# A change to a kernel

A Trainium2 kernel in Tile. Each change is traced through the code before it is run; then its result is given, and at the end why.

## The inputs

From the reference program:

~~~python
kernel_name = 'mk_macaron_d1_jaxref_r4_7a335f'
~~~

The reference program's inputs, by name, type and shape:

~~~text
L0_attn_x: float32 [8, 1024, 256]
L0_attn_qkv_w: float32 [768, 256]
L0_attn_qkv_b: float32 [768]
L0_attn_out_w: float32 [256, 256]
L0_attn_out_b: float32 [256]
L0_attn_gate_w: float32 [256, 256]
L0_attn_gate_b: float32 [256]
L0_attn_pos_bias: float32 [40, 16]
L0_attn_scale_embed: float32 [40, 16]
L0_attn_if_gain: float32 [16]
L0_ffn_W_r: float32 [256, 256]
L0_ffn_W_k: float32 [256, 256]
L0_ffn_W_v: float32 [256, 256]
L0_ffn_mu_r: float32 [256]
L0_ffn_mu_k: float32 [256]
~~~

## The kernel

This version passes the check below. Lines that stand in the diff are not repeated here, as marked.

~~~python
from contextlib import ExitStack
import concourse.bass as bass
import concourse.tile as tile
from concourse import mybir
from concourse._compat import with_exitstack
from concourse.masks import make_identity
F32 = mybir.dt.float32
F32R = mybir.dt.float32r
I32 = mybir.dt.int32
AF = mybir.ActivationFunctionType
ALU = mybir.AluOpType
AX = mybir.AxisListType
PSUM = bass.MemoryType.PSUM
DRAM = bass.MemoryType.DRAM
B, N, C, H, HD = 8, 1024, 256, 16, 16
NT = N // 128
NCH = B * N // 256
LW = 32
# ... lines 19 to 27 stand in the diff
FARG = [(0, 2), (2, 5), (5, 7)]
EPS = 1e-5
RSQRT_SEED = float(0x5F3759DF)
ROW = 1024
SKEW = ROW + 16
BLK = 32 * SKEW
PADF = 512
# ... lines 35 to 43 stand in the diff
def macaron(ctx: ExitStack, tc: tile.TileContext, x, wffn, watt, wo, cols, rows, pbias, se, mask, out):
    nc = tc.nc
    pool = lambda name, bufs, **k: ctx.enter_context(tc.tile_pool(name=name, bufs=bufs, **k))
    const = pool("const", 1)
    dram = pool("dram", 1, space=DRAM)
    ident = const.tile([128, 128], F32, name="ident")
    make_identity(nc, ident)
    w_f = const.tile([128, 3, 2, 256], F32, name="w_f")
    wr, wk, wv = w_f[:, 0], w_f[:, 1], w_f[:, 2]
    col = const.tile([128, 14], F32, name="col")
    mu_r, mu_k, b_q, b_k, b_g, gain, slot = (col[:, 2 * i : 2 * i + 2] for i in range(7))
    wot = const.tile([128, 2, 256], F32, name="wot")
    row = const.tile([128, 2, 256], F32, name="row")
    bv, bo = row[:, 0], row[:, 1]
    bias = const.tile([128, NO * 16], F32, name="bias")
    msk = const.tile([128, 3, NO], F32, name="msk")
    wa_hi = const.tile([128, 4, 2, 256], F32R, name="wa_hi")
# ... lines 61 to 114 stand in the diff
                ident.rearrange("p (q h d) -> p h q d", q=4, h=2),
                AX.X,
                ALU.add,
# ... lines 118 to 127 stand in the diff
                    se_f.unsqueeze(2).to_broadcast([128, NO, 4]),
# ... lines 129 to 508 stand in the diff
    import numpy as np
    heads = np.arange(H)
    perm = np.concatenate([np.arange(16 * h, 16 * h + 16) for h in np.concatenate([heads[0::2], heads[1::2]])])
    a = {k[3:]: np.asarray(v) for k, v in i.items()}
    qkv_w, qkv_b = a["attn_qkv_w"], a["attn_qkv_b"]
    col = lambda v: v.reshape(2, 128).T
    half = lambda v: [col(v)[:, 0], col(v)[:, 1]]
    arr = {}
    arr["x"] = a["attn_x"].reshape(B * N, C)
    arr["wffn"] = np.stack([a["ffn_W_r"].T, a["ffn_W_k"].T, a["ffn_W_v"].T])
    arr["watt"] = np.stack([qkv_w[:256].T, qkv_w[256:512].T, qkv_w[512:][perm].T, a["attn_gate_w"][perm].T])
    arr["wo"] = a["attn_out_w"][:, perm].T
    arr["cols"] = np.stack(
        half(a["ffn_mu_r"])
        + half(a["ffn_mu_k"])
        + half(qkv_b[:256])
        + half(qkv_b[256:512])
        + half(a["attn_gate_b"][perm])
        + half(np.repeat(a["attn_if_gain"], HD)[perm])
        + [np.float32(np.arange(128) % 4 < 2), np.float32(np.arange(128) % 4 >= 2)],
        axis=1,
    )
    arr["rows"] = np.stack([qkv_b[512:][perm], a["attn_out_b"]])
    offs = sorted(ORDER)
    idx = np.array([offs.index(o) for o in ORDER])
    pb = a["attn_pos_bias"][idx]
    arr["pbias"] = pb.reshape(NO, 8, 2).transpose(0, 2, 1).reshape(1, -1)
    arr["se"] = a["attn_scale_embed"][idx].T
    pos = np.arange(384).reshape(3, 128, 1)
    arr["mask"] = np.where(pos >= np.array(ORDER), 0.0, -1e30).astype(np.float32)
    return {k: np.ascontiguousarray(arr[k]) for k in _INS}
def kernel(**inputs):
    import numpy as _np
    import concourse.bacc as _bacc
    import concourse.tile as _tile
    from concourse import mybir as _mybir
    from concourse.bass_utils import run_bass_kernel_spmd as _run
    laid = _layout(inputs)
    nc = _bacc.Bacc("TRN2", target_bir_lowering=False, num_devices=1)
    arrays, args = {}, []
    for name in _INS:
        a = laid[name]
        arrays[f"in_{name}_dram"] = a
        args.append(nc.dram_tensor(f"in_{name}_dram", a.shape, _mybir.dt.from_np(a.dtype), kind="ExternalInput").ap())
    for i, (shape, dtype) in enumerate(_OUTS):
        dt = _mybir.dt.from_np(_np.dtype(dtype))
        args.append(nc.dram_tensor(f"out_{i}_dram", shape, dt, kind="ExternalOutput").ap())
    with _tile.TileContext(nc, schedule_with_timeline_sim=True) as tc:
        macaron(tc, *args)
    r = _run(nc, [arrays], core_ids=[0])
    return r.results[0]["out_0_dram"].reshape(B, N, C)
~~~

## The check

Each version is built for the chip and then run in the instruction-level simulator with its race detector on. The run must end, and the outputs must be finite and agree with the reference within bounds. A version can fail by a data race, a semaphore race, a deadlock, NaN or inf, wrong values, a read of memory that it has not written, or a refusal by the build. The simulator fills memory that was never written with NaN and refuses most reads of bytes that still belong to an earlier tile. Tile gives a tile its slot at its first write; tiles of one tag take their slots in the order in which the code first writes them, while other ready work may be reordered; a deadlock over slots is found when the kernel is built.

## Change 1, to the kernel above

~~~diff
--- before.py
+++ after.py
@@ -19,9 +19,6 @@
 FAR = [384, 256, 192, 128, 64, 96, 48]
 ORDER = [LW - u for u in range(LW + 1)] + FAR
 NO = len(ORDER)
-KROW = 32
-NK = KROW // 16
-NR = 128 // KROW
 NL = LW + 1
 NF = len(FAR)
 FW = 22
@@ -35,9 +32,19 @@
 SF_T = 16 * ROW - 16
 VPAD = 96
 VROW = 2 * 8 * 17
-F2A = 28
-TRACE = (0, 3.6, -4.4, -8.1, -10.6)
-RANK = (0, 5.1, -4.4, -8.1, -10.6)
+PX1, PVN, PGA = 8, 5, 4
+XN, LGB, PDB, PTB, YTB = 2, 3, 1, 2, 1
+SETUP = (95.45, 96.3, 97.2)
+PLAN = {
+    "f1": (-4.5, -3.9, -3.88, -3.8, -3.75, -3.7, -3.66, -3.62, -3.55, -3.5, -3.4, -3.3, -3.2, -3.1),
+    "p": (-2.7, -2.68, -2.6, -2.55, -2.5, -2.4, -2.3, -2.2, -2.1, -1.95, -1.9, -1.85),
+    "far": (((-1.1, -1.05), (-0.9, -0.85)), ((-1.1, -1.05), (-1.03, -1.0), (-0.95, -0.9), (-0.85, -0.8))),
+    "loc": (-1.3, -1.25),
+    "att": (
+        *(-0.2, -0.1, 0.0, 0.03, 0.05, 0.08, 0.11, 0.17, 0.24, 0.27, 0.38, 0.42, 0.55, 0.6, 0.65, 0.7, 0.75, 0.8),
+    ),
+    "f2": (1.35, 1.4, 1.45, 1.5, 1.55, 1.6, 1.65, 1.75, 1.8, 1.9, 2.0, 2.1, 2.2, 2.4),
+}
 def flat(t, off, *dims):
     return bass.AP(tensor=t.tensor, offset=off, ap=[list(d) for d in dims])
 @with_exitstack
@@ -61,54 +68,58 @@
     wa_lo = const.tile([128, 4, 2, 256], F32R, name="wa_lo")
     seb = const.tile([128, 2, NO, 4], F32, name="seb")
     own = const.tile([128, 8], F32, name="own")
-    kown = const.tile([128, NK], F32, name="kown")
+    kown = const.tile([128, 4], F32, name="kown")
+    bk4 = const.tile([128, 4, 2], F32, name="bk4")
     half = const.tile([128, 4], F32, name="half")
     nc.gpsimd.memset(half, -0.5)
     vw = [const.tile([128, 4, 2, 8, 17], F32, name=f"vw{i}") for i in range(2)]
     sl_d = [dram.tile([4 * 4 * BLK], F32, name=f"sl{i}") for i in range(2)]
-    sf_d = dram.tile([PADF + 64 * SF_T + 512], F32, name="sf")
+    sf_d = [dram.tile([PADF + 64 * SF_T + 512], F32, name=f"sf{i}") for i in range(2)]
     pd_d = dram.tile([4 * 4 * BLK], F32, name="pd")
     v_d = [dram.tile([(VPAD + N) * VROW], F32, name=f"vd{i}") for i in range(2)]
     pstat = pool("pstat", 3)
-    px1 = pool("px1", 13)
+    px1 = pool("px1", PX1)
     pw = pool("pw", 1)
     ps = pool("ps", 1, space=PSUM)
-    pq = pool("pq", 4)
-    pk = pool("pk", 3)
-    pvn = pool("pvn", 6)
+    pq = pool("pq", 2)
+    pk = pool("pk", 2)
+    pvn = pool("pvn", PVN)
     psb = pool("psb", 2)
-    pga = pool("pga", 5)
-    def load_ffn():
-        nc.sync.dma_start(w_f, wffn.rearrange("w (c p) d -> p w c d", p=128))
-        nc.vector.tensor_scalar(w_f[:, 2], w_f[:, 2], 0.25, None, ALU.mult)
-    def load_att():
+    pga = pool("pga", PGA)
+    lazy = {}
+    def setup():
         with tc.tile_pool(name="setup", bufs=1) as sp:
+            nc.sync.dma_start(w_f, wffn.rearrange("w (c p) d -> p w c d", p=128))
             wst = sp.tile([128, 4, 2, 256], F32, name="wst")
             nc.sync.dma_start(wst, watt.rearrange("w (c p) d -> p w c d", p=128))
+            nc.sync.dma_start(row, rows.unsqueeze(0).to_broadcast([128, 2, 256]))
+            zero = sp.tile([128, 4 * 512], F32, name="zero")
+            nc.gpsimd.memset(zero, 0.0)
+            nc.sync.dma_start(bias, pbias.to_broadcast([128, NO * 16]))
+            nc.sync.dma_start(msk, mask.rearrange("t p u -> p t u"))
+            nc.sync.dma_start(wot, wo.rearrange("(c p) d -> p c d", p=128))
+            se_f = sp.tile([128, NO], F32, name="se_f")
+            nc.sync.dma_start(se_f, se.unsqueeze(0).to_broadcast([8, 16, NO]))
+            yield
+            nc.gpsimd.tensor_scalar(w_f[:, 2], w_f[:, 2], 0.25, 0.0, ALU.mult, ALU.add)
+            for t in vw:
+                nc.gpsimd.memset(t, 0.0)
+            for i in range(2):
+                nc.sync.dma_start(v_d[i][0 : VPAD * VROW].rearrange("(p w) -> p w", p=VPAD), zero[:VPAD, :VROW])
+            for sf in sf_d:
+                nc.sync.dma_start(sf[0:PADF].rearrange("(p w) -> p w", p=16), zero[:16, : PADF // 16])
+                for c0, c1, w in ((0, 5, 384), (5, 10, 384), (10, 15, 384), (15, 16, 368)):
+                    o = PADF + c0 * ROW + ROW - 384
+                    nc.sync.dma_start(flat(sf, o, (SF_T, 32), (ROW, c1 - c0), (1, w)), zero[:32, : (c1 - c0) * w])
+            nc.sync.dma_start(flat(pd_d, NL * 16, (4 * SKEW, 128), (SKEW, 4), (1, SKEW - NL * 16)), zero[:, : 4 * 512])
             nc.vector.tensor_scalar(wst[:, 0], wst[:, 0], 0.25, None, ALU.mult)
             nc.vector.tensor_copy(wa_hi, wst)
             nc.vector.tensor_tensor(wa_lo, wst, wa_hi.bitcast(F32), ALU.subtract)
             nc.vector.tensor_scalar(b_q, b_q, 0.25, None, ALU.mult)
             nc.vector.tensor_scalar(b_g, b_g, 0.5, None, ALU.mult)
-            nc.sync.dma_start(row, rows.unsqueeze(0).to_broadcast([128, 2, 256]))
-            for t in vw:
-                nc.gpsimd.memset(t, 0.0)
-            zero = sp.tile([128, 4 * 512], F32, name="zero")
-            nc.gpsimd.memset(zero, 0.0)
-            for i in range(2):
-                nc.sync.dma_start(v_d[i][0 : VPAD * VROW].rearrange("(p w) -> p w", p=VPAD), zero[:VPAD, :VROW])
-            nc.sync.dma_start(sf_d[0:PADF].rearrange("(p w) -> p w", p=16), zero[:16, : PADF // 16])
-            for c0, c1, w in ((0, 8, 384), (8, 15, 384), (15, 16, 368)):
-                o = PADF + c0 * ROW + ROW - 384
-                nc.sync.dma_start(flat(sf_d, o, (SF_T, 32), (ROW, c1 - c0), (1, w)), zero[:32, : w].unsqueeze(1).to_broadcast([32, c1 - c0, w]))
-            nc.sync.dma_start(flat(pd_d, NL * 16, (4 * SKEW, 128), (SKEW, 4), (1, SKEW - NL * 16)), zero[:, : 4 * 512])
-            nc.sync.dma_start(bias, pbias.to_broadcast([128, NO * 16]))
-            nc.sync.dma_start(msk, mask.rearrange("t p u -> p t u"))
-            nc.sync.dma_start(wot, wo.rearrange("(c p) d -> p c d", p=128))
+            yield
             for c in range(2):
                 nc.vector.tensor_scalar(wot[:, c], wot[:, c], gain[:, c : c + 1], 0.5, ALU.mult, ALU.mult)
-            se_f = sp.tile([128, NO], F32, name="se_f")
-            nc.sync.dma_start(se_f, se.unsqueeze(0).to_broadcast([8, 16, NO]))
             nc.vector.tensor_scalar(se_f, se_f, 4.0, None, ALU.mult)
             nc.vector.tensor_reduce(
                 own.rearrange("p (h q) -> p h q", h=2),
@@ -118,10 +129,12 @@
             )
             nc.vector.tensor_reduce(
                 kown.rearrange("p (h q) -> p h q", h=2),
-                own.rearrange("p (h r q) -> p h q r", h=2, r=NR),
+                own.rearrange("p (h r q) -> p h q r", h=2, r=2),
                 AX.X,
                 ALU.add,
             )
+            for m in range(4):
+                nc.vector.tensor_scalar(bk4[:, m], b_k, kown[:, m : m + 1], None, ALU.mult)
             for h2 in range(2):
                 nc.vector.tensor_tensor(
                     seb[:, h2],
@@ -129,380 +142,395 @@
                     own[:, 4 * h2 : 4 * h2 + 4].unsqueeze(1).to_broadcast([128, NO, 4]),
                     ALU.mult,
                 )
-    x1, gate, qs, ks, vn, v3s = {}, {}, {}, {}, {}, {}
+        lazy["pat"] = pool("pat", 2)
+        lazy["pv1"] = pool("pv1", 2)
+        yield
+    x1, gate, qs, ks, vn, v3s, yts, lasts, lgs = {}, {}, {}, {}, {}, {}, {}, {}, {}
     def mm(o, l, r, start, stop):
         nc.tensor.matmul(o, l, r, start=start, stop=stop)
-    def norm_stats(xs, s):
-        n = 2 * len(xs)
+    def normed(x2, s):
         small = lambda name, shape: pstat.tile(shape, F32, name=name, tag=name + s, bufs=2)
-        mv = small("mv", [128, n, 2])
-        for i in range(n):
+        mv = small("mv", [128, 2, 2])
+        for i in range(2):
             st = small("st", [128, 6])
-            nc.vector.bn_stats(st, xs[i // 2][:, i % 2])
+            nc.vector.bn_stats(st, x2[:, i])
             nc.vector.bn_aggr(mv[:, i], st)
-        va, y, t, nb = (small(a, [128, n]) for a in ("va", "y", "t", "nb"))
+        yield
+        va, y, t, nb = (small(a, [128, 2]) for a in ("va", "y", "t", "nb"))
         e = nc.gpsimd
         e.tensor_scalar(va, mv[:, :, 1], EPS, 1.0, ALU.add, ALU.mult)
-        e.tensor_tensor(y, va, half[:, 0:n], ALU.pow)
+        e.tensor_tensor(y, va, half[:, 0:2], ALU.pow)
         e.tensor_tensor(t, y, y, ALU.mult)
         e.tensor_tensor(t, t, va, ALU.mult)
         e.tensor_scalar(t, t, -0.5, 1.5, ALU.mult, ALU.add)
         e.tensor_tensor(y, y, t, ALU.mult)
+        yield
         nc.vector.scalar_tensor_tensor(nb, mv[:, :, 0], -1.0, y, ALU.mult, ALU.mult)
-        return y, nb
-    def norm_transposed(x2, y, nb, k0, s):
-        tr = ps.tile([128, 2, 256], F32, name="tr", tag="psw", bufs=2)
+        yield
+        tr = ps.tile([128, 2, 256], F32, name="tr", tag="ps" + s)
         for i in range(2):
-            k = k0 + i
-            xn = pw.tile([128, 256], F32, name="xn", tag="xn" + s, bufs=2)
-            nc.scalar.activation(xn, x2[:, i], AF.Identity, bias=nb[:, k : k + 1], scale=y[:, k : k + 1])
+            xn = pw.tile([128, 256], F32, name="xn", tag="xn" + s, bufs=XN)
+            nc.scalar.activation(xn, x2[:, i], AF.Identity, bias=nb[:, i : i + 1], scale=y[:, i : i + 1])
             for c in range(2):
                 nc.tensor.transpose(tr[:, c, i * 128 : i * 128 + 128], xn[:, c * 128 : c * 128 + 128], ident)
+        yield
         return tr
-    def ffn(take, done, lane, singles):
-        last = None
-        for c in range(NCH):
-            s = lane(c)
-            if c in singles:
-                pair, k = [take(c)], 0
-            elif c % 2 == 0:
-                pair, k = [take(c), take(c + 1)], 0
-            else:
-                k = 1
-            if k == 0:
-                y, nb = norm_stats(pair, s)
-            x2 = pair[k]
-            tr = norm_transposed(x2, y, nb, 2 * k, s)
-            xt = pw.tile([128, 2, 257], F32, name="xt", tag="xt" + s)
-            if c % 4 == 0:
-                nc.gpsimd.memset(xt[:, :, 0:1], 0.0)
-            else:
-                nc.gpsimd.tensor_copy(xt[:, :, 0:1], last)
-            nc.scalar.copy(xt[:, :, 1:257], tr)
-            if c % 4 < 3:
-                last = pstat.tile([128, 2, 1], F32, name="last", tag="last" + s)
-                nc.gpsimd.tensor_copy(last, xt[:, :, 256:257])
-            xk = pw.tile([128, 2, 256], F32, name="xk", tag="xk" + s)
-            xr = pw.tile([128, 2, 256], F32, name="xr", tag="xr" + s)
-            prev = xt[:, :, 0:256]
-            nc.vector.tensor_tensor(xr, xt[:, :, 1:257], prev, ALU.subtract)
-            for o, mu in ((xk, mu_k), (xr, mu_r)):
-                for h in range(2):
-                    nc.vector.scalar_tensor_tensor(o[:, h], xr[:, h], mu[:, h : h + 1], prev[:, h], ALU.mult, ALU.add)
-            p = ps.tile([128, 2, 256], F32, name="p", tag="psw", bufs=2)
-            for d in range(2):
-                for h in range(2):
-                    mm(p[:, d], wk[:, h, d * 128 : d * 128 + 128], xk[:, h], h == 0, h == 1)
-            nc.scalar.activation(xk, p, AF.Relu)
-            p = ps.tile([128, 2, 256], F32, name="p", tag="psw", bufs=2)
-            for i in range(2):
-                for h in range(2):
-                    mm(p[:, i], xr[:, h, i * 128 : i * 128 + 128], wr[:, h], h == 0, h == 1)
-            nc.scalar.activation(xr, p, AF.Tanh, scale=0.5)
-            nc.gpsimd.tensor_tensor(xk, xk, xk, ALU.mult)
-            p = ps.tile([128, 2, 256], F32, name="p", tag="psw", bufs=2)
-            for i in range(2):
-                for h in range(2):
-                    mm(p[:, i], xk[:, h, i * 128 : i * 128 + 128], wv[:, h], h == 0, h == 1)
-            nc.vector.scalar_tensor_tensor(xr, xr, 1.0, p, ALU.add, ALU.mult)
-            nc.gpsimd.tensor_tensor(x2, x2, xr, ALU.add)
-            done(c, x2)
-            yield
-    def stage_f1():
-        def load(c):
+    def ffn(c, s):
+        if s == "a":
             t = x1[c] = px1.tile([128, 2, 256], F32, name="x1")
             nc.sync.dma_start(t, x[c * 256 : c * 256 + 256].rearrange("(t p) c -> p t c", p=128))
-            if c == 0:
-                load_ffn()
-            return t
-        return ffn(load, lambda c, o: None, lambda c: "b" if c == 1 else "a", (0, 1))
-    def stage_f2():
-        def store(c, o):
-            nc.sync.dma_start(out[c * 256 : c * 256 + 256].rearrange("(t p) c -> p t c", p=128), o)
-        return ffn(lambda c: x1.pop(c), store, lambda c: "a" if c > F2A and c % 2 else "b", (NCH - 2, NCH - 1))
-    def stage_p():
-        for c in range(NCH):
-            i, cq = c // 2, c % 2
-            k = 0 if c < 2 else cq
-            if k == 0:
-                y, nb = norm_stats([x1[c]] if c < 2 else [x1[c], x1[c + 1]], "p")
-            gt = gate[c] = pga.tile([128, 2, 256], F32, name="gt")
-            s = "b" if c == 1 else "p"
-            tr = norm_transposed(x1[c], y, nb, 2 * k, s)
-            xh = pw.tile([128, 2, 256], F32R, name="xh", tag="xk" + s)
-            xl = pw.tile([128, 2, 256], F32R, name="xl", tag="xr" + s)
-            nc.scalar.copy(xh, tr)
-            nc.vector.tensor_tensor(xl, tr, xh.bitcast(F32), ALU.subtract)
-            def proj(w):
-                p = ps.tile([128, 2, 256], F32, name="p", tag="psw", bufs=2)
-                for g in range(2):
-                    first = True
-                    for h in range(2):
-                        wh = wa_hi[:, w, h, g * 128 : g * 128 + 128]
-                        wl = wa_lo[:, w, h, g * 128 : g * 128 + 128]
-                        for l, r in ((wh, xh[:, h]), (wh, xl[:, h]), (wl, xh[:, h])):
-                            mm(p[:, g], l, r, first, h == 1 and l is wl)
-                            first = False
-                return p
-            if cq == 0:
-                qs[i] = pq.tile([128, 2, 512], F32, name="qst")
-                ks[i] = [pk.tile([128, NK, LW + 512], F32, name=f"kst{g}") for g in range(2)]
-                for g in range(2):
-                    pad = ks[i][g][:, :, 0:LW]
-                    if i % 2:
-                        nc.gpsimd.tensor_copy(pad, ks[i - 1][g][:, :, 512 : 512 + LW])
-                    else:
-                        nc.gpsimd.memset(pad, 0.0)
-            p = proj(0)
+            yield
+        x2 = x1[c]
+        tr = yield from normed(x2, s)
+        xt = pw.tile([128, 2, 257], F32, name="xt", tag="xt" + s)
+        if c % 4 == 0:
+            nc.gpsimd.memset(xt[:, :, 0:1], 0.0)
+        else:
+            nc.gpsimd.tensor_copy(xt[:, :, 0:1], lasts[s])
+        nc.scalar.copy(xt[:, :, 1:257], tr)
+        yield
+        xk = pw.tile([128, 2, 256], F32, name="xk", tag="xk" + s)
+        xr = pw.tile([128, 2, 256], F32, name="xr", tag="xr" + s)
+        prev = xt[:, :, 0:256]
+        nc.gpsimd.tensor_tensor(xr, xt[:, :, 1:257], prev, ALU.subtract)
+        if c % 4 < 3:
+            lasts[s] = pstat.tile([128, 2, 1], F32, name="last", tag="last" + s)
+            nc.gpsimd.tensor_copy(lasts[s], xt[:, :, 256:257])
+        yield
+        mix = lambda o, mu, h: nc.vector.scalar_tensor_tensor(
+            o[:, h], xr[:, h], mu[:, h : h + 1], prev[:, h], ALU.mult, ALU.add
+        )
+        for h in range(2):
+            mix(xk, mu_k, h)
+        for h in range(2):
+            mix(xr, mu_r, h)
+        yield
+        p = ps.tile([128, 2, 256], F32, name="p", tag="ps" + s)
+        for d in range(2):
+            for h in range(2):
+                mm(p[:, d], wk[:, h, d * 128 : d * 128 + 128], xk[:, h], h == 0, h == 1)
+        nc.scalar.activation(xk, p, AF.Relu)
+        yield
+        p = ps.tile([128, 2, 256], F32, name="p", tag="ps" + s)
+        for i in range(2):
+            for h in range(2):
+                mm(p[:, i], xr[:, h, i * 128 : i * 128 + 128], wr[:, h], h == 0, h == 1)
+        nc.scalar.activation(xk, xk, AF.Square)
+        yield
+        nc.scalar.activation(xr, p, AF.Tanh, scale=0.5)
+        yield
+        p = ps.tile([128, 2, 256], F32, name="p", tag="ps" + s)
+        for i in range(2):
+            for h in range(2):
+                mm(p[:, i], xk[:, h, i * 128 : i * 128 + 128], wv[:, h], h == 0, h == 1)
+        yield
+        nc.vector.scalar_tensor_tensor(xr, xr, 1.0, p, ALU.add, ALU.mult)
+        yield
+        nc.gpsimd.tensor_tensor(x2, x2, xr, ALU.add)
+        yield
+        if s == "b":
+            nc.sync.dma_start(out[c * 256 : c * 256 + 256].rearrange("(t p) c -> p t c", p=128), x1.pop(c))
+            yield
+    def project(c):
+        i, cq = c // 2, c % 2
+        tr = yield from normed(x1[c], "p")
+        xh = pw.tile([128, 2, 256], F32R, name="xh")
+        xl = pw.tile([128, 2, 256], F32R, name="xl")
+        nc.scalar.copy(xh, tr)
+        nc.vector.tensor_tensor(xl, tr, xh.bitcast(F32), ALU.subtract)
+        nc.gpsimd.tensor_tensor(x1[c], x1[c], bo.unsqueeze(1).to_broadcast([128, 2, 256]), ALU.add)
+        yield
+        def proj(w):
+            p = ps.tile([128, 2, 256], F32, name="p", tag="psp")
             for g in range(2):
+                first = True
+                for h in range(2):
+                    wh = wa_hi[:, w, h, g * 128 : g * 128 + 128]
+                    wl = wa_lo[:, w, h, g * 128 : g * 128 + 128]
+                    for l, r in ((wh, xh[:, h]), (wh, xl[:, h]), (wl, xh[:, h])):
+                        mm(p[:, g], l, r, first, h == 1 and l is wl)
+                        first = False
+            return p
+        if cq == 0:
+            qs[i] = pq.tile([128, 2, 512], F32, name="qst")
+        p = proj(0)
+        for g in range(2):
+            nc.scalar.activation(qs[i][:, g, cq * 256 : cq * 256 + 256], p[:, g], AF.Identity, bias=b_q[:, g : g + 1])
+        yield
+        if cq == 0:
+            ks[i] = [pk.tile([128, 4, LW + 512], F32, name=f"kst{g}") for g in range(2)]
+            for g in range(2):
+                pad = ks[i][g][:, :, 0:LW]
+                if i % 2:
+                    nc.gpsimd.tensor_copy(pad, ks[i - 1][g][:, :, 512 : 512 + LW])
+                else:
+                    nc.gpsimd.memset(pad, 0.0)
+        p = proj(1)
+        yield
+        o = LW + cq * 256
+        for g in range(2):
+            for m in range(4):
                 nc.scalar.activation(
-                    qs[i][:, g, cq * 256 : cq * 256 + 256], p[:, g], AF.Identity, bias=b_q[:, g : g + 1]
+                    ks[i][g][:, m, o : o + 256],
+                    p[:, g],
+                    AF.Identity,
+                    bias=bk4[:, m, g : g + 1],
+                    scale=kown[:, m : m + 1],
                 )
-            p = proj(1)
+        yield
+        gt = gate[c] = pga.tile([128, 2, 256], F32, name="gt")
+        p = proj(3)
+        for g in range(2):
+            nc.scalar.activation(gt[:, g], p[:, g], AF.Tanh, bias=b_g[:, g : g + 1], scale=0.5)
+        yield
+        p = ps.tile([128, 512], F32, name="p", tag="psp")
+        for k in range(2):
+            first = True
+            for h in range(2):
+                a, al = xh[:, h, k * 128 : k * 128 + 128], xl[:, h, k * 128 : k * 128 + 128]
+                for l, r in ((a, wa_hi[:, 2, h]), (a, wa_lo[:, 2, h]), (al, wa_hi[:, 2, h])):
+                    mm(p[:, k * 256 : k * 256 + 256], l, r, first, h == 1 and l is al)
+                    first = False
+        v = vn[c] = pvn.tile([128, 2, 16, 17], F32, name="vn")
+        nc.gpsimd.memset(v[:, :, :, 16:17], 1.0)
+        yield
+        nc.vector.tensor_tensor(
+            v[:, :, :, 0:16],
+            p.rearrange("p (t h d) -> p t h d", t=2, h=16),
+            bv.rearrange("p (h d) -> p h d", h=16).unsqueeze(1).to_broadcast([128, 2, 16, 16]),
+            ALU.add,
+        )
+        yield
+        r0 = (VPAD + c % 4 * 256) * VROW
+        nc.sync.dma_start(
+            flat(v_d[i // 2 % 2], r0, (VROW, 128), (128 * VROW, 2), (1, VROW)), v.rearrange("p t h w -> p t (h w)")
+        )
+        yield
+    def scores(o, i, q4, keys):
+        p = [ps.tile([128, 512], F32, name="p", tag=f"psq{r}") for r in range(2)]
+        for g in range(2):
+            for s in range(len(q4(0))):
+                for j in range(len(keys(q4(0)[s]))):
+                    for a in range(4):
+                        ms = q4(a)[s]
+                        j0, kt, js = keys(ms)[j]
+                        for r in range(2):
+                            pp = p[r][32 * a : 32 * a + 32].rearrange("n (h g q j) -> n h g q j", h=2, g=2, q=2)
+                            rows = slice(64 * r, 64 * r + 64)
+                            kk = ks[kt][g][rows, :, js].rearrange("n (h q) j -> n h q j", h=2)
+                            w = kk.shape[3]
+                            mm(pp[:, :, g, :, s * 32 + j0 : s * 32 + j0 + w], qs[i][rows, g, ms], kk, True, True)
+        for r in range(2):
+            nc.scalar.copy(
+                o.rearrange("n j h g q -> n j (h g) q")[:, :, :, 2 * r : 2 * r + 2],
+                p[r].rearrange("n (k q j) -> n j k q", k=4, q=2),
+            )
+    def far(i, th):
+        hf = i % 2
+        ns = 2 - hf
+        sf = psb.tile([128, 64, 2, 2, 4], F32, name="sf")
+        scores(
+            sf,
+            i,
+            lambda a: [slice(c, 512, 16) for c in range((4 * th + a) * ns, (4 * th + a + 1) * ns)],
+            lambda ms: [(32 * j, i - hf + j, slice(LW + ms.start, LW + 512, 16)) for j in range(hf + 1)],
+        )
+        yield
+        for a in range(4):
+            c = (4 * th + a) * ns
+            o = PADF + hf * 32 * SF_T + c * ROW
+            src = sf[32 * a : 32 * a + 32].rearrange("n j h g q -> n (j h g q)")
+            if hf == 0:
+                dst = flat(sf_d[i // 2 % 2], o, (SF_T, 32), (ROW, 2), (1, 512))
+                src = src.rearrange("n (s w) -> n s w", s=2)
+            else:
+                w = ROW - 16 if c == 15 else ROW
+                dst, src = flat(sf_d[i // 2 % 2], o, (SF_T, 32), (1, w)), src[:, :w]
+            nc.sync.dma_start(dst, src)
+        yield
+    def local(tt):
+        i, t = tt // 4, tt % 4
+        sl = psb.tile([128, 64, 2, 2, 4], F32, name="sl")
+        scores(
+            sl,
+            i,
+            lambda a: [slice(t * 128 + 32 * a, t * 128 + 32 * a + 32)],
+            lambda ms: [(0, i, slice(ms.start, ms.start + 64))],
+        )
+        yield
+        for a in range(4):
+            nc.sync.dma_start(
+                flat(sl_d[i % 2], (4 * t + a) * BLK, (ROW, 32), (1, ROW)),
+                sl[32 * a : 32 * a + 32].rearrange("n j h g q -> n (j h g q)"),
+            )
+        yield
+    def attend(tt):
+        pat, pv1 = lazy["pat"], lazy["pv1"]
+        b, t = tt // NT, tt % NT
+        c, n0 = tt // 2, tt % 2 * 128
+        i, t4 = tt // 4, tt % 4
+        lg = pat.tile([128, NO, 16], F32, name="lg", bufs=LGB)
+        ll = lg[:, 0:NL].rearrange("p u e -> p (u e)")
+        lf = lg[:, NL:]
+        nc.sync.dma_start(ll, flat(sl_d[i % 2], 4 * t4 * BLK, (SKEW, 128), (1, NL * 16)))
+        ef = pat.tile([128, FW, 16], F32, name="ef")
+        nc.sync.dma_start(
+            ef.rearrange("p u e -> p (u e)"), flat(sf_d[b % 2], PADF - 384 + t * 128 * ROW, (ROW, 128), (1, FW * 16))
+        )
+        yield
+        vwt = vw[tt % 2]
+        for h2 in range(2):
+            nc.sync.dma_start(
+                vwt[h2::2, :, h2].rearrange("p q a w -> p q (a w)"),
+                flat(v_d[b % 2], (VPAD - LW + t * 128) * VROW + h2 * 136, (VROW, 64), (32 * VROW, 4), (1, 136)),
+            )
+        v3 = v3s[tt] = pv1.tile([128, 3, 16, 17], F32, name="v3")
+        o = (VPAD + t * 128) * VROW
+        nc.sync.dma_start(
+            v3[:, 0:2].rearrange("p k h w -> p k (h w)"),
+            flat(v_d[b % 2], o - 64 * VROW, (VROW, 128), (-32 * VROW, 2), (1, VROW)),
+        )
+        nc.sync.dma_start(
+            v3[:, 2].rearrange("p h w -> p (h w)"), flat(v_d[b % 2], o - 48 * VROW, (VROW, 128), (1, VROW))
+        )
+        yield
+        for h2 in range(2):
+            gp = ps.tile([128, NO, 8], F32, name="gp")
             for g in range(2):
+                mm(gp[:, :, 4 * g : 4 * g + 4], qs[i][:, g, t4 * 128 : t4 * 128 + 128], seb[:, h2], True, True)
+            yield
+            e = slice(8 * h2, 8 * h2 + 8)
+            nc.vector.scalar_tensor_tensor(lg[:, 0:NL, e], gp[:, 0:NL], 1.0, lg[:, 0:NL, e], ALU.add, ALU.mult)
+            for k0, k1 in FARG:
+                w0, w1 = (24 - FAR[k] // 16 for k in (k0, k1 - 1))
                 nc.vector.scalar_tensor_tensor(
-                    ks[i][g][:, :, LW + cq * 256 : LW + cq * 256 + 256],
-                    p[:, g].unsqueeze(1).to_broadcast([128, NK, 256]),
-                    b_k[:, g : g + 1],
-                    kown.unsqueeze(2).to_broadcast([128, NK, 256]),
+                    lf[:, k0:k1, e],
+                    gp[:, NL + k0 : NL + k1],
+                    1.0,
+                    ef[:, w0 : w1 + 1 : (w1 - w0) // (k1 - k0 - 1), e],
                     ALU.add,
                     ALU.mult,
                 )
-            p = proj(3)
-            for g in range(2):
-                nc.scalar.activation(gt[:, g], p[:, g], AF.Tanh, bias=b_g[:, g : g + 1], scale=0.5)
-            p = ps.tile([128, 512], F32, name="p", tag="psw", bufs=2)
-            for k in range(2):
-                first = True
-                for h in range(2):
-                    a, al = xh[:, h, k * 128 : k * 128 + 128], xl[:, h, k * 128 : k * 128 + 128]
-                    for l, r in ((a, wa_hi[:, 2, h]), (a, wa_lo[:, 2, h]), (al, wa_hi[:, 2, h])):
-                        mm(p[:, k * 256 : k * 256 + 256], l, r, first, h == 1 and l is al)
-                        first = False
-            v = vn[c] = pvn.tile([128, 2, 16, 17], F32, name="vn")
-            nc.gpsimd.memset(v[:, :, :, 16:17], 1.0)
-            nc.vector.tensor_tensor(
-                v[:, :, :, 0:16],
-                p.rearrange("p (t h d) -> p t h d", t=2, h=16),
-                bv.rearrange("p (h d) -> p h d", h=16).unsqueeze(1).to_broadcast([128, 2, 16, 16]),
-                ALU.add,
-            )
-            r0 = (VPAD + c % 4 * 256) * VROW
-            nc.sync.dma_start(
-                flat(v_d[i // 2 % 2], r0, (VROW, 128), (128 * VROW, 2), (1, VROW)), v.rearrange("p t h w -> p t (h w)")
-            )
-            nc.gpsimd.tensor_tensor(x1[c], x1[c], bo.unsqueeze(1).to_broadcast([128, 2, 256]), ALU.add)
-            yield
-    def stage_qk():
-        def scores(o, i, q4, keys):
-            p = ps.tile([128, NR, 512], F32, name="p", tag="psq")
-            for g in range(2):
-                for s in range(len(q4(0))):
-                    for a in range(4):
-                        for r in range(NR):
-                            pp = p[32 * a : 32 * a + 32, r, 0:256].rearrange("n (h g j) -> n h g j", h=2, g=2)[:, :, g]
-                            rows = slice(KROW * r, KROW * r + KROW)
-                            w = 64 // len(q4(a))
-                            ms = q4(a)[s]
-                            for j0, kt, sl_ in keys(ms):
-                                kk = ks[kt][g][rows, :, sl_]
-                                w = kk.shape[2]
-                                mm(pp[:, :, s * 32 + j0 : s * 32 + j0 + w], qs[i][rows, g, ms], kk, True, True)
-            nc.scalar.copy(o.rearrange("n j h g q -> n j (h g) q"),
-                p[:, :, 0:256].rearrange("n q (k j) -> n j k q", k=4))
-        for i in range(2 * B):
-            hf = i % 2
-            far = sf_d
-            ns = 2 - hf
-            nth = 4 // ns
-            for th in range(nth):
-                sf = psb.tile([128, 64, 2, 2, 4], F32, name="sl")
-                scores(
-                    sf,
-                    i,
-                    lambda a: [slice(c, 512, 16) for c in range((4 * th + a) * ns, (4 * th + a + 1) * ns)],
-                    lambda ms: [(32 * j, i - hf + j, slice(LW + ms.start, LW + 512, 16)) for j in range(hf + 1)],
-                )
-                for a in range(4):
-                    c = (4 * th + a) * ns
-                    o = PADF + hf * 32 * SF_T + c * ROW
-                    src = sf[32 * a : 32 * a + 32].rearrange("n j h g q -> n (j h g q)")
-                    if hf == 0:
-                        dst = flat(far, o, (SF_T, 32), (ROW, 2), (1, 512))
-                        src = src.rearrange("n (s w) -> n s w", s=2)
-                    else:
-                        w = ROW - 16 if c == 15 else ROW
-                        dst, src = flat(far, o, (SF_T, 32), (1, w)), src[:, :w]
-                    nc.sync.dma_start(dst, src)
-                if 2 * th + 2 == nth:
-                    yield
-            yield
-            for t in range(4):
-                sl = psb.tile([128, 64, 2, 2, 4], F32, name="sl")
-                scores(
-                    sl,
-                    i,
-                    lambda a: [slice(t * 128 + 32 * a, t * 128 + 32 * a + 32)],
-                    lambda ms: [(0, i, slice(ms.start, ms.start + 64))],
-                )
-                for a in range(4):
-                    nc.sync.dma_start(
-                        flat(sl_d[i % 2], (4 * t + a) * BLK, (ROW, 32), (1, ROW)),
-                        sl[32 * a : 32 * a + 32].rearrange("n j h g q -> n (j h g q)"),
-                    )
-                if t % 2:
-                    yield
-    def stage_att():
-        for tt in range(B * NT):
-            b, t = tt // NT, tt % NT
-            c, n0 = tt // 2, tt % 2 * 128
-            i, t4 = tt // 4, tt % 4
-            lg = pat.tile([128, NO, 16], F32, name="lg", bufs=3)
-            ll = lg[:, 0:NL].rearrange("p u e -> p (u e)")
-            lf = lg[:, NL:]
-            nc.sync.dma_start(ll, flat(sl_d[i % 2], 4 * t4 * BLK, (SKEW, 128), (1, NL * 16)))
-            ef = pat.tile([128, FW, 16], F32, name="ef")
-            nc.sync.dma_start(
-                ef.rearrange("p u e -> p (u e)"),
-                flat(sf_d, PADF - 384 + t * 128 * ROW, (ROW, 128), (1, FW * 16)),
-            )
-            vwt = vw[tt % 2]
-            for h2 in range(2):
-                nc.sync.dma_start(
-                    vwt[h2::2, :, h2].rearrange("p q a w -> p q (a w)"),
-                    flat(v_d[b % 2], (VPAD - LW + t * 128) * VROW + h2 * 136, (VROW, 64), (32 * VROW, 4), (1, 136)),
-                )
-            v3 = v3s[tt] = pv1.tile([128, 3, 16, 17], F32, name="v3")
-            o = (VPAD + t * 128) * VROW
-            nc.sync.dma_start(
-                v3[:, 0:2].rearrange("p k h w -> p k (h w)"),
-                flat(v_d[b % 2], o - 64 * VROW, (VROW, 128), (-32 * VROW, 2), (1, VROW)),
-            )
-            nc.sync.dma_start(
-                v3[:, 2].rearrange("p h w -> p (h w)"), flat(v_d[b % 2], o - 48 * VROW, (VROW, 128), (1, VROW))
-            )
-            for h2 in range(2):
-                gp = ps.tile([128, NO, 8], F32, name="gp", tag="pst")
-                for g in range(2):
-                    q = qs[i][:, g, t4 * 128 : t4 * 128 + 128]
-                    mm(gp[:, :, 4 * g : 4 * g + 4], q, seb[:, h2], True, True)
-                e = slice(8 * h2, 8 * h2 + 8)
-                nc.vector.scalar_tensor_tensor(
-                    lg[:, 0:NL, e], gp[:, 0:NL], 1.0, lg[:, 0:NL, e], ALU.add, ALU.mult
-                )
-                for k0, k1 in FARG:
-                    w0, w1 = (24 - FAR[k] // 16 for k in (k0, k1 - 1))
-                    nc.vector.scalar_tensor_tensor(
-                        lf[:, k0:k1, e],
-                        gp[:, NL + k0 : NL + k1],
-                        1.0,
-                        ef[:, w0 : w1 + 1 : (w1 - w0) // (k1 - k0 - 1), e],
-                        ALU.add,
-                        ALU.mult,
-                    )
-            la = lg.rearrange("p u e -> p (u e)")
-            nc.gpsimd.tensor_tensor(la, la, bias, ALU.add)
-            if t < 3:
-                nc.gpsimd.tensor_tensor(lg, lg, msk[:, t].unsqueeze(2).to_broadcast([128, NO, 16]), ALU.add)
-            mx = pstat.tile([128, 16], F32, name="mx")
-            nc.vector.tensor_reduce(mx, lg.rearrange("p u e -> p e u"), AX.X, ALU.max)
-            nc.vector.tensor_tensor(lg, lg, mx.unsqueeze(1).to_broadcast([128, NO, 16]), ALU.subtract)
-            nc.scalar.activation(la, la, AF.Exp)
-            nc.scalar.dma_start(flat(pd_d, 4 * t4 * BLK, (SKEW, 128), (1, NL * 16)), ll)
-            pd = pat.tile([128, ROW], F32, name="pd", bufs=1)
-            nc.sync.dma_start(pd, flat(pd_d, 4 * t4 * BLK, (ROW, 32), (BLK, 4), (1, ROW)))
-            fs = pstat.tile([128, 16], F32, name="fs")
-            nc.vector.tensor_reduce(fs, lf.rearrange("p k e -> p e k"), AX.X, ALU.add)
-            shifted = [
-                (3, lambda: vn[(tt - 3) // 2][:, (tt - 3) % 2]),
-                (2, lambda: vn[(tt - 2) // 2][:, (tt - 2) % 2]),
-                (1, lambda: v3s[tt - 1][:, 0]),
-                (1, lambda: vn[(tt - 1) // 2][:, (tt - 1) % 2]),
-                (0, lambda: v3[:, 0]),
-                (0, lambda: v3[:, 1]),
-                (0, lambda: v3[:, 2]),
-            ]
-            prod = pw.tile([128, NF, 16, 16], F32, name="prod")
-            k0 = 0
-            while shifted[k0][0] > t:
-                k0 += 1
-            for k in range(k0, NF):
-                nc.gpsimd.tensor_tensor(
-                    prod[:, k],
-                    shifted[k][1]()[:, :, 0:16],
-                    lf[:, k].unsqueeze(2).to_broadcast([128, 16, 16]),
-                    ALU.mult,
-                )
-            acc = pat.tile([128, 256], F32, name="acc")
-            terms = prod.rearrange("p k h d -> p k (h d)")[:, k0:]
-            n = NF - k0
-            while n > 1:
-                m = n // 2
-                o = acc.unsqueeze(1) if n == 2 else terms[:, 0:m]
-                nc.vector.tensor_tensor(o, terms[:, 0:m], terms[:, n - m : n], ALU.add)
-                n -= m
-            pv = ps.tile([128, 2, 8, 17], F32, name="pv", tag="psy")
-            for g in range(2):
-                tr = ps.tile([128, 512], F32, name="tra", tag="pst")
-                for pr in range(4):
-                    nc.tensor.transpose(
-                        tr[:, pr * 128 : pr * 128 + 128],
-                        pd.rearrange("p (m e) -> p m e", e=8)[:, :, 4 * g + pr],
-                        ident,
-                    )
-                ptt = pw.tile([128, 4, 128], F32, name="ptt")
-                nc.scalar.copy(ptt.rearrange("p q n -> p (q n)"), tr)
-                for pr in range(4):
-                    for q in range(4):
-                        mm(
-                            pv[32 * q : 32 * q + 32, :, 4 * g + pr],
-                            ptt[:, pr, q:128:4],
-                            vwt[:, q, :, 4 * g + pr],
-                            True,
-                            True,
-                        )
-            rc = pstat.tile([128, 16], F32, name="rc")
-            nc.vector.tensor_tensor(rc, pv[:, :, :, 16:17].rearrange("p a b o -> p (a b o)"), fs, ALU.add)
-            nc.vector.reciprocal(rc, rc)
-            a16 = lambda a: a.rearrange("p (h d) -> p h d", d=16)
-            nc.vector.tensor_tensor(a16(acc), pv.rearrange("p a b d -> p (a b) d")[:, :, 0:16], a16(acc), ALU.add)
-            nc.vector.tensor_tensor(a16(acc), a16(acc), rc.unsqueeze(2).to_broadcast([128, 16, 16]), ALU.mult)
-            if n0 == 0:
-                yt = pw.tile([128, 2, 256], F32, name="yt")
-            tr = ps.tile([128, 512], F32, name="tra", tag="psy")
-            for h in range(2):
-                nc.tensor.transpose(tr[:, h * 128 : h * 128 + 128], acc[:, h * 128 : h * 128 + 128], ident)
-            nc.vector.scalar_tensor_tensor(
-                yt[:, :, n0 : n0 + 128],
-                gate[c][:, :, n0 : n0 + 128],
-                1.0,
-                tr[:, 0:256].rearrange("p (c n) -> p c n", c=2),
-                ALU.add,
+            yield
+        la = lg.rearrange("p u e -> p (u e)")
+        nc.gpsimd.tensor_tensor(la, la, bias, ALU.add)
+        if t < 3:
+            nc.gpsimd.tensor_tensor(lg, lg, msk[:, t].unsqueeze(2).to_broadcast([128, NO, 16]), ALU.add)
+        yield
+        mx = pstat.tile([128, 16], F32, name="mx")
+        nc.vector.tensor_reduce(mx, lg.rearrange("p u e -> p e u"), AX.X, ALU.max)
+        nc.vector.tensor_tensor(lg, lg, mx.unsqueeze(1).to_broadcast([128, NO, 16]), ALU.subtract)
+        yield
+        nc.scalar.activation(la, la, AF.Exp)
+        nc.scalar.dma_start(flat(pd_d, 4 * t4 * BLK, (SKEW, 128), (1, NL * 16)), ll)
+        yield
+        shifted = [
+            (3, lambda: vn[(tt - 3) // 2][:, (tt - 3) % 2]),
+            (2, lambda: vn[(tt - 2) // 2][:, (tt - 2) % 2]),
+            (1, lambda: v3s[tt - 1][:, 0]),
+            (1, lambda: vn[(tt - 1) // 2][:, (tt - 1) % 2]),
+            (0, lambda: v3[:, 0]),
+            (0, lambda: v3[:, 1]),
+            (0, lambda: v3[:, 2]),
+        ]
+        prod = pw.tile([128, NF, 16, 16], F32, name="prod")
+        k0 = 0
+        while shifted[k0][0] > t:
+            k0 += 1
+        for k in range(k0, NF):
+            nc.gpsimd.tensor_tensor(
+                prod[:, k],
+                shifted[k][1]()[:, :, 0:16],
+                lf[:, k].unsqueeze(2).to_broadcast([128, 16, 16]),
                 ALU.mult,
             )
-            if n0:
-                p = ps.tile([128, 512], F32, name="tra", tag="psy")
-                for k in range(2):
-                    for h in range(2):
-                        mm(p[:, k * 256 : k * 256 + 256], yt[:, h, k * 128 : k * 128 + 128], wot[:, h], h == 0, h == 1)
-                xx = x1[c].rearrange("p t c -> p (t c)")
-                nc.vector.tensor_tensor(xx, xx, p, ALU.add)
-            yield
-    f1, pj, qk, f2 = stage_f1(), stage_p(), stage_qk(), stage_f2()
+        yield
+        pd = pat.tile([128, ROW], F32, name="pd", bufs=PDB)
+        nc.sync.dma_start(pd, flat(pd_d, 4 * t4 * BLK, (ROW, 32), (BLK, 4), (1, ROW)))
+        yield
+        fs = pstat.tile([128, 16], F32, name="fs")
+        nc.vector.tensor_reduce(fs, lf.rearrange("p k e -> p e k"), AX.X, ALU.add)
+        acc = pat.tile([128, 256], F32, name="acc")
+        terms = prod.rearrange("p k h d -> p k (h d)")[:, k0:]
+        n = NF - k0
+        while n > 1:
+            m = n // 2
+            o = acc.unsqueeze(1) if n == 2 else terms[:, 0:m]
+            nc.vector.tensor_tensor(o, terms[:, 0:m], terms[:, n - m : n], ALU.add)
+            n -= m
+        yield
+        ptts = []
+        for g in range(2):
+            tr = ps.tile([128, 512], F32, name="tra", tag="pst")
+            for pr in range(4):
+                nc.tensor.transpose(
+                    tr[:, pr * 128 : pr * 128 + 128],
+                    pd.rearrange("p (m e) -> p m e", e=8)[:, :, 4 * g + pr],
+                    ident,
+                )
+            ptt = pw.tile([128, 4, 128], F32, name="ptt", bufs=PTB)
+            nc.scalar.copy(ptt.rearrange("p q n -> p (q n)"), tr)
+            ptts.append(ptt)
+            yield
+        pv = ps.tile([128, 2, 8, 17], F32, name="pv", tag="psy")
+        for g in range(2):
+            for pr in range(4):
+                for q in range(4):
+                    mm(
+                        pv[32 * q : 32 * q + 32, :, 4 * g + pr],
+                        ptts[g][:, pr, q:128:4],
+                        vwt[:, q, :, 4 * g + pr],
+                        True,
+                        True,
+                    )
+        yield
+        rc = pstat.tile([128, 16], F32, name="rc")
+        nc.vector.tensor_tensor(rc, pv[:, :, :, 16:17].rearrange("p a b o -> p (a b o)"), fs, ALU.add)
+        nc.vector.reciprocal(rc, rc)
+        a16 = lambda a: a.rearrange("p (h d) -> p h d", d=16)
+        nc.vector.tensor_tensor(a16(acc), pv.rearrange("p a b d -> p (a b) d")[:, :, 0:16], a16(acc), ALU.add)
+        nc.vector.tensor_tensor(a16(acc), a16(acc), rc.unsqueeze(2).to_broadcast([128, 16, 16]), ALU.mult)
+        yield
+        if n0 == 0:
+            yts[c] = pw.tile([128, 2, 256], F32, name="yt", bufs=YTB)
+        yt = yts[c]
+        tr = ps.tile([128, 512], F32, name="tra", tag="psy")
+        for h in range(2):
+            nc.tensor.transpose(tr[:, h * 128 : h * 128 + 128], acc[:, h * 128 : h * 128 + 128], ident)
+        nc.vector.scalar_tensor_tensor(
+            yt[:, :, n0 : n0 + 128],
+            gate[c][:, :, n0 : n0 + 128],
+            1.0,
+            tr[:, 0:256].rearrange("p (c n) -> p c n", c=2),
+            ALU.add,
+            ALU.mult,
+        )
+        yield
+        if n0:
+            p = ps.tile([128, 512], F32, name="tra", tag="psy")
+            for k in range(2):
+                for h in range(2):
+                    mm(p[:, k * 256 : k * 256 + 256], yt[:, h, k * 128 : k * 128 + 128], wot[:, h], h == 0, h == 1)
+            xx = x1[c].rearrange("p t c -> p (t c)")
+            nc.vector.tensor_tensor(xx, xx, p, ALU.add)
+        yield
     nc.sync.dma_start(col, cols)
-    next(f1)
-    load_att()
-    pat = pool("pat", 2)
-    pv1 = pool("pv1", 2)
-    at = stage_att()
-    steps = [(k, 0, at) for k in range(B * NT)]
-    steps += [(k, 1, f2) for k in range(0, 2 * NCH, 2)]
-    steps += [(k, 2, qk) for k in range(B * NT)]
-    steps += [(k, 3, pj) for k in range(0, 2 * NCH, 2)]
-    steps += [(k, 4, f1) for k in range(2, 2 * NCH, 2)]
-    for k, kind, stage in sorted(steps, key=lambda s: (s[0] + TRACE[s[1]], s[1])):
-        with tc.high_priority(-int(1000 * (k + RANK[kind] + 20))):
-            next(stage)
+    steps = []
+    add = lambda kind, place, gen, times: steps.extend((place + t, kind, j, gen) for j, t in enumerate(times))
+    add("0", -100, setup(), SETUP)
+    for c in range(NCH):
+        add("f1", c, ffn(c, "a"), PLAN["f1"])
+        add("p", c, project(c), PLAN["p"])
+        add("f2", c, ffn(c, "b"), PLAN["f2"])
+    for i in range(2 * B):
+        for th in range(2 + 2 * (i % 2)):
+            add("far", 2 * i, far(i, th), PLAN["far"][i % 2][th])
+    for tt in range(B * NT):
+        add("loc", tt / 2, local(tt), PLAN["loc"])
+        add("att", tt / 2, attend(tt), PLAN["att"])
+    with tc.manual_schedule():
+        for place, kind, j, gen in sorted(steps, key=lambda s: s[:3]):
+            next(gen)
 _INS = ["x", "wffn", "watt", "wo", "cols", "rows", "pbias", "se", "mask"]
 _OUTS = [((B * N, C), "float32")]
 def _layout(i):
~~~

### Trace

1. The diff, hunk by hunk.
- Constants: `KROW`, `NK`, `NR`, `F2A`, `TRACE` and `RANK` go. Pool depths `PX1`, `PVN`, `PGA`, `LGB`, `PTB` and others, plus `SETUP` and `PLAN`, come.
- Setup: `kown` becomes [128,4] and `bk4` is new. `sf_d` is two DRAM buffers, pool depths shrink, and `setup()` is a generator in three parts that also opens `pat` and `pv1`.
- Reduction: `kown` uses r=2, and `bk4` is computed.
- Body: every stage becomes a per-chunk generator. PSUM tags become psa, psb, psp, psq0, psq1, gp, pst and psy. Scores use K=64 row tiles. Emission follows sorted places inside `tc.manual_schedule()`.

2. Do the generators yield often enough for the plan? `normed` yields 4 times.
- `ffn("a")`: load 1 + 4 + xt, sub, mix, relu, square, tanh, wv, stt, add = 14, matching 14 entries. `ffn("b")` drops the load and adds the store: 14.
- `project`: 4 + 8 = 12, matching 12.
- `attend`: 2 + 4 + 12 = 18, matching 18. `far` and `local`: 2 each. `setup`: 3.
- Even i has two `far` th values and odd i has four; `PLAN["far"]` holds two and four. No StopIteration arises.

3. PSUM space. Eight tags at bufs=1, each at most 512 fp32 (`gp` is 40*8=320), fill exactly 8 banks. It fits with nothing left over.

4. Could one PSUM slot be claimed while its old tile still has later readers?
- psa: `tr` is read in the next step, relu's `p` in its own step, tanh reads `p` before the wv group, and stt comes before the next chunk. Chunk c ends at c-3.1; chunk c+1's stats are at c-2.9.
- psb: last read c+2.1; the next `tr` is at about c+2.6.
- psp: the `proj(1)` result is read one step later, before `proj(3)`.
- gp: h2=0 is written at 0.0 and read at 0.03, then 0.05 and 0.08; the next tt starts at 0.5.
- psy: `pv` 0.65 to 0.7, then 0.75 and 0.8; the next is 1.15.
- psq0, psq1 and pst are drained in the step that writes them.
No cycle over banks.

5. The same question for SBUF slots, where depths shrank.
- `qst`, 2: qs[i] is first written at 2i-2.4. The last reader of qs[i-2] is attend(4i-5), second gp, at 2i-2.5+0.05 = 2i-2.45. It is earlier, by 0.05.
- `kst`, 2: ks[i] starts at 2i-2.3. For even i, far(i-1) reads ks[i-2] up to 2i-2.85; locals end earlier.
- `vn`, 5: vn[c] is last read by tt=2c+4 at c+2.27; vn[c+5] is written at c+3.05.
- `gt`, 4: last read c+1.25, next c+1.9. `x1`, 8: store at c+2.4, next load c+3.5.
- `v3`, 2: last read by tt+1 at 0.77; slot wanted at 0.9. `lg`, 3: last read 0.42, wanted at 1.3. `prod`: 0.27 to 0.42, next 0.77. `pd`: 0.38 to 0.6, next 0.88. `acc` (2), `ptt` (2) and `yt` (1, c+0.75 to c+1.3, next c+1.75) also clear.
The emitted order releases each slot first.

6. Is any producer emitted after its consumer?
- far(i) at 2i-1.1 needs chunk 2i+1's keys: 2i+1-2.2 = 2i-1.2. Earlier.
- local(4i) at 2i-1.3 runs before that, but reads key columns up to 96+64=160, and chunk 2i filled up to 32+256=288. Its queries are in chunk 2i also. local(4i+1) at 2i-0.8 is after both chunks.
- attend(4i) reads `sf_d` at 2i-0.2; far(i) stores end by 2i-0.8. `sl_d` is stored at tt/2-1.25, `v_d` at c-1.85.
- ffn b begins at c+1.35; attend(2c+1) adds into x1 at c+1.3.
- Setup is at -4.55, -3.7, -2.8. The 0.25 on wv precedes the wv matmul at -3.3; `wa_hi` precedes project(0) at -2.7; `bk4` precedes -2.2; `lazy["pat"]` precedes -0.2.
All are ordered.

7. Is the K=64 regrouping right? Partition = 64r+32q+16h+d. `own` is the indicator of (h, r q); reducing over r gives `kown[h,q]`, column m=2h+q. `kk` splits m as (h q). The output is `(h g q j)` = 2*2*2*64 = 512, copied to q slot `2 * r : 2 * r + 2`. The e index (h g q4) is as before. The key value scale*p+bias = kown*p + b_k*kown equals the former (p+b_k)*kown.

8. Do row tiles collide? Rows 0-63 write only tag psq0 and rows 64-127 only psq1. The Trainium skill's page on PSUM says different row tiles must not write one bank at once; here each bank has one row tile. Every score matmul starts and stops its own group, on columns disjoint within its 32 partitions, so clearing bits loses no sum.

9. Is DRAM scratch covered? Both `sf_d` get the pad and the tails: 5+5+5+1 rows of c, with 5*384=1920 of `zero`'s 2048 columns. For even halves the 512 written plus the 384 tail contain the read window, whose highest key is m-3 and whose lowest reach is 384 back. The c=15 tail of 368 matches `SF_T`. The flattened source against a three-dim destination has the form of the `pd_d` line in the passing code, 4*512=2048. `sl_d` reads end at 31*1040+528=32768 = 32*1024, all written.

10. SBUF bytes: const about 40352, pstat 1920, px1 16384, pw 35904, pq 8192, pk 34816, pvn 10880, psb 16384, pga 8192, giving 173024. Then `pat`+`pv1` 23168 gives 196192; the setup pool (16544) is smaller and closed before them. The usable space, about 208 KiB, is not approached. The setup pool is the innermost at its exit, since no pool opens between its yields.

11. Operand legality. GpSimd touches only SBUF (`xr` subtract, `w_f` scale, products). Each Vector op has one PSUM tensor at most. Activation takes [128,1] `bk4` and `kown`. `Square` in place follows relu on ScalarE, before the wv matmul. Closed.

12. Weighing. The riskiest access is the qs slot: project's first write at 2i-2.4 against the gp matmul at 2i-2.45, closed by `0.05` in `PLAN["att"]`. The local read before chunk 2i+1 closes by 160 ≤ 288. The inner workings of `manual_schedule` are not printed; a sequence with producers and releases first gives no cycle. The forecast is a pass.

Verdict before the run: it passes the check (chance of passing: 84 in 100).

### Result

The version passed the check.

## Why change 1 passed

A near version deadlocked:

~~~text
DeadlockException: Deadlock detected!
Tile kst0_1260 (needed by I-1262, InstMemset from kernel.py::259) is waiting for a slot of tag 'kst0' (without tag= or offset=, a tile's tag is its name) of pool 'pk' (bufs=2); all of that tag's slots are held by kst0_316, kst0_682.
Tile p_1336 (needed by I-1337, InstMatmult from kernel.py::147) is waiting for a slot of tag 'psp' of pool 'ps' (bufs=1); all of that tag's slots are held by p_1297.
If the tiles on a line above must be live at the same time, raise bufs= for their tag or give some of them another tag.
  line 580, in kernel: with _tile.TileContext(nc, schedule_with_timeline_sim=True) as tc:
~~~

From that version to this one (the hunks that bear on the fault; 7 others are left out):

~~~diff
--- before.py
+++ after.py
@@ -33,14 +33,16 @@
 VPAD = 96
 VROW = 2 * 8 * 17
-PX1, PVN, PGA = 11, 6, 5
+PX1, PVN, PGA = 8, 5, 4
 XN, LGB, PDB, PTB, YTB = 2, 3, 1, 2, 1
-SETUP = (92.0, 92.6, 94.0)
+SETUP = (95.45, 96.3, 97.2)
 PLAN = {
-    "f1": (-8.0, -7.0, -6.9, -6.8, -6.7, -6.6, -6.5, -6.4, -6.3, -6.2, -6.1, -6.0, -5.9, -5.8),
-    "p": (-5.6, -5.5, -5.4, -5.3, -5.2, -5.1, -5.0, -4.9, -4.8, -4.7, -4.6),
-    "far": (((-3.4, -3.3), (-2.9, -2.8)), ((-3.4, -3.35), (-3.3, -3.25), (-3.2, -3.15), (-3.1, -3.0))),
-    "loc": (-1.7, -1.6),
-    "att": (-0.9, -0.4, -0.3, -0.2, -0.1, 0.0, 0.1, 0.4, 0.45, 0.5, 0.6, 0.65, 0.7, 0.75, 0.8),
-    "f2": (1.7, 1.8, 1.9, 2.0, 2.1, 2.2, 2.3, 2.4, 2.5, 2.6, 2.7, 2.8, 2.9, 3.0),
+    "f1": (-4.5, -3.9, -3.88, -3.8, -3.75, -3.7, -3.66, -3.62, -3.55, -3.5, -3.4, -3.3, -3.2, -3.1),
+    "p": (-2.7, -2.68, -2.6, -2.55, -2.5, -2.4, -2.3, -2.2, -2.1, -1.95, -1.9, -1.85),
+    "far": (((-1.1, -1.05), (-0.9, -0.85)), ((-1.1, -1.05), (-1.03, -1.0), (-0.95, -0.9), (-0.85, -0.8))),
+    "loc": (-1.3, -1.25),
+    "att": (
+        *(-0.2, -0.1, 0.0, 0.03, 0.05, 0.08, 0.11, 0.17, 0.24, 0.27, 0.38, 0.42, 0.55, 0.6, 0.65, 0.7, 0.75, 0.8),
+    ),
+    "f2": (1.35, 1.4, 1.45, 1.5, 1.55, 1.6, 1.65, 1.75, 1.8, 1.9, 2.0, 2.1, 2.2, 2.4),
 }
 def flat(t, off, *dims):
@@ -251,4 +254,9 @@
         if cq == 0:
             qs[i] = pq.tile([128, 2, 512], F32, name="qst")
+        p = proj(0)
+        for g in range(2):
+            nc.scalar.activation(qs[i][:, g, cq * 256 : cq * 256 + 256], p[:, g], AF.Identity, bias=b_q[:, g : g + 1])
+        yield
+        if cq == 0:
             ks[i] = [pk.tile([128, 4, LW + 512], F32, name=f"kst{g}") for g in range(2)]
             for g in range(2):
@@ -258,8 +266,4 @@
                 else:
                     nc.gpsimd.memset(pad, 0.0)
-        p = proj(0)
-        for g in range(2):
-            nc.scalar.activation(qs[i][:, g, cq * 256 : cq * 256 + 256], p[:, g], AF.Identity, bias=b_q[:, g : g + 1])
-        yield
         p = proj(1)
         yield
~~~

The rule comes from the code and the message: in `tc.manual_schedule()` the sorted places fix each engine's order, so a slot's last reader placed behind the next tile's first write can be held up by it; placing each slot's last reader before the next tile's first write avoids this deadlock. `pk` holds two tiles of each `kst` tag.

Here `ks[i]` is first written at 2i-2.3. For i=2 that is 1.7, while the last readers of `ks[0]` are `far(1)`, whose last scores stand at 2-0.85 = 1.15, and `local(3)` at 1.5-1.3 = 0.2. `qst` is tighter: 2i-2.4 against the second gp matmul at 2i-2.45.

The near version's `PLAN["p"]` put the same `kst` memset at 4-5.1 = -1.1, but `"loc": (-1.7, -1.6)` put `local(2)` at -0.7 and `local(3)` at -0.2. Both read `ks[0]`, so the memset waited for readers emitted behind it. The message names this: `kst0_1260` waits while `kst0_316` and `kst0_682` hold both slots. The `psp` line is likely a consequence, a projection tile whose reader writes into `kst`. Moving the `kst` block behind `proj(0)` is not what saves it; at 2i-2.4 it would still follow 2i-2.85.

The kernel before the change had one `sf_d`; the near version's is not printed. Here `far(2)` stores from 4-1.05 = 2.95 on, before `attend(7)` loads at 3.3. It writes only the first half of its buffer, though, and that load reads the second half, which `far(3)` first stores at 6-1.05 = 4.95, so these places alone do not show that `sf_d[i // 2 % 2]` is needed. A run with one buffer and these places: not run.

The trace in hindsight. The forecast was right. Step 5 decided it: it compared the last reader with the next first write for `qst`, `kst` and the other shrunken pools, including `far(i-1)` at 2i-2.85 against 2i-2.3. Step 4 is false in "the next `tr` is at about c+2.6": it is at c+1+1.5 = c+2.5, still after c+2.1. Step 9 checked that both `sf_d` buffers are filled, yet never that batch b+1's stores spare batch b's reads; the two buffers close that. Its "highest key is m-3" holds only if m counts blocks of 16 positions: the window ends at the key 48 positions back, the smallest entry of `FAR`. Step 12 rested on the unprinted workings of `manual_schedule`; the pass settles that doubt for the build and the simulator, with nothing shown about the chip.

To carry over. When a kernel's emission order becomes a hand-written timetable and pools shrink, compute for each tag the place of the last reader of the tile that holds the slot and the place of the next tile's first write; for reused DRAM scratch, compare the next overwrite with the last load.
